# A change to a kernel

A Trainium2 kernel in raw Bass. Each change is traced through the code before it is run; then its result is given, and at the end why.

## The inputs

From the reference program:

~~~python
kernel_name = 'mk_adaln_d1_jaxref_r8_6d157e'
~~~

The reference program's inputs, by name, type and shape:

~~~text
L0_attn_x: float32 [2, 1024, 128]
L0_attn_Wk: float32 [128, 128]
L0_attn_Wq: float32 [128, 128]
L0_attn_Wv: float32 [128, 128]
L0_attn_Wo: float32 [128, 128]
L0_attn_bo: float32 [128]
L0_attn_kln_w: float32 [8]
L0_attn_kln_b: float32 [8]
L0_attn_qln_w: float32 [8]
L0_attn_qln_b: float32 [8]
L0_ffn_router_w: float32 [128, 8]
L0_ffn_w1: float32 [8, 128, 512]
L0_ffn_b1: float32 [8, 512]
L0_ffn_w2: float32 [8, 512, 128]
L0_ffn_b2: float32 [8, 128]
L0_c: float32 [2, 128]
L0_wmod: float32 [128, 768]
~~~

## The kernel

This version passes the check below. Parts that the changes do not touch are left out, as marked.

~~~python
from contextlib import ExitStack
import concourse.bass as bass
from concourse import mybir
F32 = mybir.dt.float32
BF16 = mybir.dt.bfloat16
I32 = mybir.dt.int32
U32 = mybir.dt.uint32
ALU = mybir.AluOpType
ACT = mybir.ActivationFunctionType
AX = mybir.AxisListType
P = 128
EPS = 1e-5
NEG = -1e30
FAR = 1e6
# ... lines 15 to 19 left out
def adaln_block(nc, x, Wk, Wq, Wv, Wo, bo, kln_w, kln_b, qln_w, qln_b,
                router_w, w1, b1, w2, b2, c, wmod, out):
    B, T, D = x.shape
    HD = kln_w.shape[0]
    H = D // HD
    E = router_w.shape[1]
    F = w1.shape[2]
    FC = F // P
    NT = T // P
    TT = B * NT
    CAP = B * T // E
    NS = E * CAP
    SPE = CAP // P
    NP = H // 2
    SCALE = 1.0 / float(HD) ** 0.5
    XW = D + 4
    assert D == P and HD == 8 and E == 8 and NT == 8 and T * 4 == 8 * 512
# ... lines 37 to 44 left out
    ROUNDS = ([(0, p, ALL_QUERIES, 0, NT) for p in range(NP)]
              + [(1, p, FIRST_HALF, 0, NT // 2) for p in range(NP)]
              + [(1, p, SECOND_HALF, NT // 2, NT // 2) for p in range(NP)])
    NR = len(ROUNDS)
    NU = [len(r[2]) for r in ROUNDS]
    FIRST = [sum(NU[:r]) for r in range(NR + 1)]
    WHERE = [(r, u) for r in range(NR) for u in range(NU[r])]
    TOTAL = len(WHERE)
# ... lines 53 to 59 left out
    STAGES = TT // 4
    STEPS = ["turn", "project", "modulate", "turn_h", "logits", "counts"]
    ORDER = [(0, "turn"), (1, "turn"), (0, "project"), (0, "modulate"), (0, "turn_h"), (0, "logits"),
             (0, "counts"), (1, "project"), (1, "modulate"), (1, "turn_h"), (1, "logits"), (1, "counts"),
             (2, "turn"), (2, "project"), (2, "modulate"), (2, "turn_h"), (2, "logits"), (2, "counts")]
    ORDER += [(3, step) for step in STEPS]
    ON_PE = [step for step in ORDER if step[1] != "modulate"]
    SIDE = {(0, 2): ("parts", 0), (0, 6): ("parts", 1), (1, 2): ("parts", 2), (1, 6): ("parts", 3),
            (2, 2): ("rows", 0), (3, 2): ("bias", 0), (3, 6): ("bias", 1)}
    for item, at in zip(ORDER, ((9, 0), (16, 0), (16, 1), (16, 2), (17, 2), (17, 4), (18, 0), (18, 3), (19, 0),
                                (19, 4), (19, 6), (20, 2), (20, 5), (21, 0), (21, 1), (22, 2), (22, 4), (23, 0))):
        SIDE[at] = item
# ... lines 72 to 78 stand in the diff
            return ctx.enter_context(nc.sbuf_tensor(name, shape, dt))
        def ps(name, shape):
            return ctx.enter_context(nc.psum_tensor(name, shape, F32))
        def sem(name):
            return ctx.enter_context(nc.semaphore(name))
        psS = [ps("psS0", [P, 2, 512]), ps("psS1", [P, 2, 512])]
        psO = [ps("psO0", [P, 512]), ps("psO1", [P, 512])]
        psN = ps("psN", [P, 512])
        psM = ps("psM", [P, 512])
        ident = sb("ident", [P, P])
        onesb = sb("onesb", [P, P], BF16)
        upper = sb("upper", [P, P], BF16)
        e8 = sb("e8", [HD, P])
        mask = sb("mask", [P, T])
        desc8 = sb("desc8", [P, NT, E])
        tokid = sb("tokid", [P, TT])
        zeros = sb("zeros", [P, XW * SPE])
        epsc = sb("epsc", [P, 1])
        warm = sb("warm", [P, 1])
        xt = sb("xt", [P, TT, D])
        wst = sb("wst", [P, 2, D])
        wmean = sb("wmean", [P, 2 * H])
        wcen = sb("wcen", [P, 2, D])
        wqk = sb("wqk", [P, 2, D])
        wv = sb("wv", [P, D])
        wo = sb("wo", [P, D])
        bob = sb("bob", [P, D])
        lnr = sb("lnr", [4, HD])
        lnb = sb("lnb", [1, 4, HD])
        crow = sb("crow", [B, D])
        wm = sb("wm", [P, 6 * D])
        rw = sb("rw", [P, E])
        b1r = sb("b1r", [E, F])
        cT = sb("cT", [P, B])
        silu = sb("silu", [P, 3, B])
        silub = sb("silub", [P, B, P])
        sT = sb("sT", [P, B])
# ... lines 116 to 119 left out
        modr = sb("modr", [P, B, 4, D])
        gsign = sb("gsign", [P, B, 2, D])
# ... lines 122 to 125 left out
        flag = sb("flag", [1, 1], I32)
# ... lines 127 to 129 left out
        xn = sb("xn", [P, NT, D])
        hT = sb("hT", [P, T])
# ... lines 132 to 135 left out
        qkn = sb("qkn", [P, NT, 2, D])
        qkf = sb("qkf", [P, 2, 512])
        res = sb("res", [P, 2, 512])
        parts = sb("parts", [P, 2, 3, T], BF16)
        stack = [sb(f"stack{b}", [P, 2, NP, T], BF16) for b in range(B)]
        qz = sb("qz", [P, 2, 2, T], BF16)
# ... lines 142 to 144 left out
        mparts = parts[:, :, :, :].rearrange("p a n t -> p (a n t)")[0:H, 0:3 * T].rearrange("p (n t) -> p n t", n=3)
# ... lines 146 to 151 left out
        attn = sb("attn", [P, NT, D])
        attnT = sb("attnT", [P, T])
        h2 = sb("h2", [P, NT, XW])
# ... lines 155 to 157 left out
        oh = sb("oh", [P, STAGES, 4, E], BF16)
        ohs32 = sb("ohs32", [P, 3, E])
        ohsum = sb("ohsum", [P, 3, E], BF16)
        slot = sb("slot", [P, TT], U32)
# ... lines 162 to 174 stand in the diff
        l_x = [sem(f"l_x{b}") for b in range(B)]
        l_qkv = sem("l_qkv")
        l_late = sem("l_late")
        l_ffn = sem("l_ffn")
# ... lines 179 to 207 left out
        k_st = [sem(f"k_st{b}") for b in range(B)]
# ... lines 209 to 220 left out
        q_z = sem("q_z")
        st_d = [sem(f"st_d{b}") for b in range(B)]
# ... lines 223 to 229 left out
        m_d = [sem(f"m_d{b}") for b in range(B)]
        s_mm = sem("s_mm")
        s_exp = sem("s_exp")
        s_mask = sem("s_mask")
        s_pv = sem("s_pv")
        o_cp = sem("o_cp")
        o_mm = sem("o_mm")
# ... lines 237 to 247 stand in the diff
        h_mm = sem("h_mm")
        h_a = sem("h_a")
# ... lines 250 to 263 stand in the diff
                order = (Q_PART, K_PART)[a]
                for g in range(2):
                    for n in range(TERMS):
                        if order[n] == part:
                            at = 64 * g + HD * n
                            engine.dma_start(stack[b][at:at + HD, a, :, :],
                                             parts[64 * g:64 * g + 64, a, part, :]).then_inc(placed, 16)
        @block.sync
        def _(sp):
            sp.dma_start(crow[:, :], c).then_inc(l_small, 16)
            sp.dma_start(xt[:, 0:NT, :], x[0].rearrange("(t p) d -> p t d", p=P)).then_inc(l_x[0], 16)
            for n, v in enumerate((qln_w, qln_b, kln_w, kln_b)):
                sp.dma_start(lnr[n:n + 1, :], v.rearrange("(a s) -> a s", a=1)).then_inc(l_small, 16)
            sp.dma_start(b1r[:, :], b1).then_inc(l_small, 16)
            sp.dma_start(wm[:, :], wmod).then_inc(l_wm, 16)
            for n, w in enumerate((Wq, Wk)):
                sp.dma_start(wst[:, n, :], w).then_inc(l_qkv, 16)
            sp.dma_start(wv[:, :], Wv).then_inc(l_qkv, 16)
            for n, v in enumerate((qln_w, qln_b, kln_w, kln_b)):
                sp.dma_start(lnb[:, n, :], v.rearrange("(a s) -> a s", a=1)).then_inc(l_late, 16)
            for b in range(1, B):
                sp.dma_start(xt[:, b * NT:(b + 1) * NT, :],
                             x[b].rearrange("(t p) d -> p t d", p=P)).then_inc(l_x[b], 16)
            sp.dma_start(wo[:, :], Wo).then_inc(l_late, 16)
            sp.dma_start(bob[:, :], bo.partition_broadcast(P)).then_inc(l_late, 16)
            sp.dma_start(rw[:, :], router_w).then_inc(l_late, 16)
            def stack_shift(b):
                sp.wait_ge(m_p, 3 * (b + 1))
                for g in range(2):
                    for n in range(3):
                        at = 64 * g + KM + n
                        sp.dma_start(stack[b][at:at + 1, 0, :, :],
                                     mparts[NP * g:NP * g + NP, n, :]).then_inc(m_d[b], 16)
            sp.wait_ge(k_st[0], 1)
            sp.wait_ge(q_r, 4)
            stack_part(sp, 0, 0, st_d[0])
            sp.wait_ge(q_2, 4)
# ... lines 301 to 310 stand in the diff
            sp.dma_start(b2b[:, :, :].rearrange("p e d -> p (e d)"),
                         b2.rearrange("e d -> (e d)").partition_broadcast(P)).then_inc(l_b2, 16)
            sp.wait_ge(k_st[1], 1)
            sp.wait_ge(b_3, 4)
            for part in range(3):
                stack_part(sp, 1, part, st_d[1])
            with sp.If(general != 0):
                stack_shift(1)
# ... lines 319 to 336 stand in the diff
            def link(ins):
                chain[0] += 1
                ins.then_inc(g_ch, 1)
                pool.wait_ge(g_ch, chain[0])
            def fill_stack(b):
                for a, value in enumerate((0.0, BF16_ONES)):
                    ins = nc.gpsimd.memset(stack[b][:, a, :, :].rearrange("p h t -> p (h t)").bitcast(F32), value)
                ins.then_inc(k_st[b], 1)
            link(nc.gpsimd.memset(ident[:, :], 0.0))
            nc.gpsimd.affine_select(out=ident[:, :], in_=ident[:, :], compare_op=ALU.not_equal, fill=1.0, base=0,
# ... lines 347 to 353 left out
            nc.gpsimd.memset(zeros[:, :], 0.0).then_inc(k_pool, 1)
            nc.gpsimd.memset(onesb[:, :], 1.0).then_inc(k_pool, 1)
# ... lines 356 to 359 left out
            nc.gpsimd.affine_select(out=upper[:, :], in_=onesb[:, 0:P], compare_op=ALU.is_ge, fill=0.0, base=0,
                                    pattern=[[1, P]], channel_multiplier=-1).then_inc(v_set, 1)
            link(nc.gpsimd.memset(mask[:, :], 0.0))
            nc.gpsimd.affine_select(out=mask[:, T - P:T], in_=mask[:, T - P:T], compare_op=ALU.is_ge, fill=NEG,
# ... lines 364 to 368 left out
            def third_parts():
                for n in range(4):
                    half, a = divmod(n, 2)
                    pool.wait_ge(q_2, n + 1)
                    nc.gpsimd.tensor_tensor(parts[:, a, 2, 512 * half:512 * half + 512], res[:, n % 2, :],
                                            parts[:, a, 1, 512 * half:512 * half + 512],
                                            ALU.subtract).then_inc(q_3, 1)
            def scatter(t):
                stage = t // 4
# ... lines 378 to 385 stand in the diff
                sent = 0
                for n in range(TOTAL):
                    r, u = WHERE[n]
                    if masked(n):
# ... lines 390 to 394 left out
                                ins = nc.gpsimd.affine_select(
                                    out=v, in_=v, compare_op=ALU.is_ge, fill=0.0, base=0,
                                    pattern=[[0, 2], [1, P]], channel_multiplier=-1)
                            at += count * P
# ... lines 399 to 405 stand in the diff
                return sent
            third_parts()
            pool.wait_ge(q_3, 4)
            stack_part(pool, 0, 2, st_g)
            stack_part(pool, 0, 1, st_g, sides=(1,))
            fill_stack(1)
# ... lines 412 to 426 stand in the diff
            nc.scalar.activation(silu[:, 0, :], cT[:, :], ACT.Exp, scale=-1.0).then_inc(c_exp, 1)
            def token_std(count, tiles):
                act.wait_ge(n_mv, count)
# ... lines 430 to 432 left out
            token_std(1, slice(0, NT))
            act.wait_ge(c_modc, 1)
            def router_exp(stage):
                act.wait_ge(t_l, stage + 1)
                tiles = slice(4 * (stage % 2), 4 * (stage % 2) + 4)
                nc.scalar.activation(rt[:, 1, tiles, :], rt[:, 0, tiles, :], ACT.Exp).then_inc(t_e, 1)
            def modulate(b, half, src):
# ... lines 440 to 443 left out
                nc.scalar.activation(hT[:, 512 * half:512 * half + 512], src[:, :], ACT.Identity,
                                     bias=modc[:, 0, b:b + 1], scale=modc[:, 1, b:b + 1]).then_inc(n_h, 1)
            def squares(b):
                for n in range(4):
# ... lines 448 to 450 left out
                    nc.scalar.activation(sq[:, n % 2, :], psS[n // 2][:, n % 2, :],
# ... lines 452 to 456 left out
                nc.scalar.activation(std[:, :], var[:, :, :].rearrange("p a c -> p (a c)"), ACT.Sqrt,
                                     bias=epsc[:, :], scale=1.0 / HD).then_inc(q_std, 1)
            def copy_v(b, src):
                for n in range(2):
                    act.wait_ge(v_mm, 2 * b + n + 1)
                    t0 = b * NT + 4 * n
                    nc.scalar.activation(v9[:, t0:t0 + 4, :, 0:HD],
                                         src[n][:, :].rearrange("p (t h s) -> p t h s", t=4, h=H),
                                         ACT.Copy).then_inc(v_cp, 1)
            def second(n):
                half, a = divmod(n, 2)
                act.wait_ge(q_r, n + 1)
                nc.scalar.activation(parts[:, a, 1, 512 * half:512 * half + 512], res[:, n % 2, :],
                                     ACT.Copy).then_inc(q_2, 1)
            for half in range(2):
                modulate(0, half, (psN, psM)[half])
            token_std(2, slice(0, NT))
            squares(0)
            copy_v(0, psO)
            for n in range(4):
# ... lines 477 to 480 left out
                nc.scalar.activation(qkf[:, n % 2, :], (psN, psM)[n % 2][:, :], ACT.Identity,
                                     bias=lncol[:, 2 * a + 1:2 * a + 2],
                                     scale=lncol[:, 2 * a:2 * a + 1]).then_inc(q_f, 1)
                if n >= 1:
                    second(n - 1)
                if n == 3:
                    modulate(1, 0, psO[0])
            second(3)
            modulate(1, 1, psO[1])
# ... lines 490 to 492 left out
            copy_v(1, (psN, psM))
            act.wait_ge(c_mr, 1)
            for b in range(B):
                ins = nc.scalar.activation(modr[:, b, :, :].rearrange("p a d -> p (a d)"), psO[b][:, :], ACT.Copy)
            ins.then_inc(c_mc, 1)
            for n in range(TOTAL):
                w = width(n)
                act.wait_ge(s_mm, n + 1)
                if n >= NPB:
                    act.wait_ge(s_pv, n - NPB + 1)
                nc.scalar.activation(pbuf[n % NPB][:, :, 0:w], psS[n % 2][:, :, 0:w], ACT.Exp).then_inc(s_exp, 1)
                if WHERE[n] in ROUTER_EXP:
                    router_exp(ROUTER_EXP[WHERE[n]])
            act.wait_ge(a_ch, 1)
            nc.scalar.activation(warm[:, :], epsc[:, :], ACT.Sqrt).then_inc(a_ch, 1)
            token_std(3, slice(4, NT))
# ... lines 509 to 529 stand in the diff
            V = nc.vector
            def link(ins):
                chain[0] += 1
                ins.then_inc(v_ch, 1)
                dve.wait_ge(v_ch, chain[0])
            def rsqrt(v, scale, a, y, t, r):
                link(V.tensor_scalar(a, v, scale, EPS, ALU.mult, ALU.add))
                link(V.tensor_scalar(t.bitcast(I32), a.bitcast(I32), 1, None, ALU.arith_shift_right))
                link(V.tensor_scalar(y.bitcast(I32), t.bitcast(I32), -1.0, float(0x5f3759df), ALU.mult, ALU.add))
                for i in range(3):
                    link(V.tensor_tensor(t, y, y, ALU.mult))
                    link(V.scalar_tensor_tensor(out=t, in0=a, scalar=-0.5, in1=t, op0=ALU.mult, op1=ALU.mult))
                    link(V.scalar_tensor_tensor(out=(r if i == 2 else y), in0=t, scalar=1.5, in1=y,
                                                op0=ALU.add, op1=ALU.mult))
# ... lines 544 to 558 left out
            def normalised(b, half):
                for t in range(4 * half, 4 * half + 4):
                    ins = V.tensor_scalar(xn[:, t, :], xt[:, b * NT + t, :], mv[:, t, 0:1], nw[:, 3, t:t + 1],
                                          ALU.subtract, ALU.mult)
# ... lines 563 to 567 left out
            V.tensor_copy(cT[:, :], psM[:, 0:B]).then_inc(c_cp, 1)
            V.tensor_copy(lnT[:, :], psM[0:HD, 4:8])
            V.tensor_copy(b1c[:, :, :].rearrange("p c e -> p (c e)"), psM[:, 32:32 + FC * E]).then_inc(c_cp, 1)
# ... lines 571 to 575 left out
            V.tensor_tensor(sT[:, :], cT[:, :], silu[:, 2, :], ALU.mult).then_inc(c_silu, 1)
# ... lines 577 to 583 left out
            V.tensor_copy(lncol[:, 2:4], psM[:, 74:76]).then_inc(c_modc, 1)
# ... lines 585 to 599 left out
            def sums(b):
                for n in range(4):
                    dve.wait_ge(q_sq, 4 * b + n + 1)
                    V.tensor_reduce(var[:, n, :].rearrange("p (c h) -> p c h", h=NP),
                                    sq[:, n % 2, :].rearrange("p (c s h) -> p c h s", s=HD, h=NP),
                                    AX.X, ALU.add).then_inc(q_var, 1)
                dve.wait_ge(q_std, b + 1)
                link(V.reciprocal(rstd[:, :], std[:, :]))
            def scaled(n, src):
                V.tensor_tensor(
                    qkn[:, 2 * n:2 * n + 2, :, :].rearrange("p t a (g s h) -> p (t a g) s h", g=2, s=HD),
                    src.rearrange("p (c s h) -> p c s h", s=HD, h=NP),
                    rstd[:, 64 * n:64 * n + 64].rearrange("p (c o h) -> p c o h", o=1, h=NP).to_broadcast(
                        [P, 8, HD, NP]), ALU.mult).then_inc(q_n, 1)
# ... lines 614 to 642 left out
            V.tensor_reduce(bsum[:, 2:4], bprod[:, 4:6, :], AX.X, ALU.add).then_inc(c_bs, 1)
# ... lines 644 to 660 left out
            V.tensor_scalar(flag[:, :], bsum[:, 6:7], 1.0, None, ALU.add).then_inc(c_fl, 1)
            def split(n):
# ... lines 663 to 669 left out
                V.tensor_scalar(qkf[:, n % 2, :], psM[:, :], lncol[:, 2 * a:2 * a + 1],
                                lncol[:, 2 * a + 1:2 * a + 2], ALU.mult, ALU.add).then_inc(b_v, 1)
# ... lines 672 to 706 left out
            def lay_q(r):
# ... lines 708 to 713 left out
                if r >= 2:
                    dve.wait_ge(s_mm, FIRST[r - 1])
                cols = slice(t0 * P, (t0 + count) * P)
                V.tensor_copy(qz[0:64, r % 2, 0, cols], stack[b][0:64, 0, p, cols])
                V.tensor_copy(qz[64:128, r % 2, 1, cols], stack[b][64:128, 0, p, cols]).then_inc(q_z, 1)
# ... lines 719 to 723 left out
            def maxima(b):
# ... lines 725 to 741 left out
                for half in range(2):
# ... lines 743 to 749 left out
                    V.tensor_scalar(negm[:, 512 * half:512 * half + 512],
                                    (psN, psM)[half][0:H, :], -1.0, None, ALU.mult).then_inc(m_cp, 1)
# ... lines 752 to 761 left out
            def copy_sums(r):
# ... lines 763 to 767 left out
                V.tensor_copy(ots[:, r % 2, cols], psO[r % 2][:, cols]).then_inc(o_cp, 1)
            def divide(r):
# ... lines 770 to 778 left out
                V.tensor_tensor(attn[:, tiles, 2 * HD * p:2 * HD * (p + 1)].rearrange("p t (g s) -> p t g s", g=2),
                                v[:, :, :, 0:HD],
                                rl[:, r % 2, tiles, :].rearrange("p t (g o) -> p t g o", o=1).to_broadcast(
                                    [P, count, 2, HD]), ALU.mult).then_inc(o_n, 1)
            def router(stage, step):
# ... lines 784 to 788 left out
                if step != "modulate":
                    dve.wait_ge(t_pe, ON_PE.index((stage, step)) + 1)
                if step in ("turn", "turn_h"):
                    V.tensor_copy(attnT[:, P * h0:P * h0 + 512], psM[:, :]).then_inc(t_v, 1)
                if step == "project":
                    xs = xt[:, t0:t0 + 4, :].rearrange("p t d -> p (t d)")
                    V.tensor_tensor(xs, xs, psM[:, :], ALU.add).then_inc(t_v, 1)
                    dve.wait_ge(t_v, index + 1)
                    tile_stats(lambda t: xt[:, t0 + t - h0, :], range(h0, h0 + 4))
                    if stage == STAGES - 1:
# ... lines 799 to 801 left out
                if step == "modulate":
                    if stage >= 2:
                        dve.wait_ge(d_d[stage - 2], 16 * 4)
                    for t in range(4):
                        ins = V.scalar_tensor_tensor(out=h2[:, h0 + t, 0:D], in0=xt[:, t0 + t, :],
                                                     scalar=mv[:, h0 + t, 0:1], in1=modr[:, b, 2, :],
                                                     op0=ALU.subtract, op1=ALU.mult)
                    link(ins)
                    for t in range(h0, h0 + 4):
                        V.scalar_tensor_tensor(out=h2[:, t, 0:D], in0=h2[:, t, 0:D], scalar=nw[:, 3, t:t + 1],
                                               in1=modr[:, b, 1, :], op0=ALU.mult, op1=ALU.add)
                    link(V.memset(h2[:, tiles, D:XW], 0.0))
                    V.tensor_scalar(h2[:, tiles, D], tokid[:, t0:t0 + 4], 1.0, None, ALU.add).then_inc(t_v, 1)
                if step == "logits":
                    lg = psM[:, 0:4 * E].rearrange("p (t e) -> p t e", e=E)
                    link(V.tensor_reduce(ro[:, 0, tiles], lg, AX.X, ALU.max))
                    V.tensor_tensor(rt[:, 0, tiles, :], lg,
                                    ro[:, 0, tiles].rearrange("p (t o) -> p t o", o=1).to_broadcast([P, 4, E]),
                                    ALU.subtract).then_inc(t_l, 1)
                    dve.wait_ge(t_l, stage + 1)
                    link(V.scalar_tensor_tensor(out=rt[:, 2, tiles, :], in0=rt[:, 0, tiles, :], scalar=0.0,
                                                in1=desc8[:, tiles, :], op0=ALU.is_ge, op1=ALU.mult))
                    link(V.tensor_reduce(ro[:, 1, tiles], rt[:, 2, tiles, :], AX.X, ALU.max))
                    V.tensor_tensor(oh[:, stage, :, :], desc8[:, tiles, :],
                                    ro[:, 1, tiles].rearrange("p (t o) -> p t o", o=1).to_broadcast([P, 4, E]),
                                    ALU.is_equal).then_inc(t_v, 1)
                    if stage + 1 < STAGES:
                        dve.wait_ge(t_v, index + 1)
                        link(V.tensor_reduce(ohs32[:, stage, :], oh[:, stage, :, :].rearrange("p t e -> p e t"),
                                             AX.X, ALU.add))
# ... lines 832 to 838 stand in the diff
                    link(V.tensor_reduce(ro[:, 2, tiles], rt[:, 1, tiles, :], AX.X, ALU.add))
                    V.reciprocal(ro[:, 3, tiles], ro[:, 2, tiles])
                    link(V.tensor_tensor(rt[:, 3, tiles, :], cnt, oh[:, stage, :, :], ALU.mult))
                    link(V.tensor_reduce(ro[:, 4, tiles], rt[:, 3, tiles, :], AX.X, ALU.add))
                    link(V.tensor_scalar(ro[:, 5, tiles], ro[:, 4, tiles], float(CAP), None, ALU.is_le))
                    V.tensor_copy(h2[:, tiles, D + 1 + b], ro[:, 3, tiles])
                    link(V.scalar_tensor_tensor(out=ro[:, 6, tiles], in0=ro[:, 1, tiles], scalar=-float(CAP),
                                                in1=ro[:, 4, tiles], op0=ALU.mult, op1=ALU.add))
                    link(V.scalar_tensor_tensor(out=ro[:, 7, tiles], in0=ro[:, 5, tiles], scalar=-FAR,
                                                in1=ro[:, 6, tiles], op0=ALU.mult, op1=ALU.add))
# ... lines 849 to 855 stand in the diff
            lay_q(1)
            def side(r, units):
                for u in units:
                    kind, k = SIDE.get((r, u), (None, 0))
                    if kind == "parts":
                        split(k)
                    elif kind == "rows":
                        mod_rows()
                    elif kind == "bias":
                        add_bias(k)
                    elif kind is not None:
                        router(kind, k)
            for r in range(NR):
# ... lines 869 to 876 left out
                if r == NP - 1:
                    with dve.If(general != 0):
                        maxima(1)
                    lay_q(NP)
                if not short and r != NP - 2 and r + 2 < NR:
                    lay_q(r + 2)
                copy_sums(r)
# ... lines 884 to 931 stand in the diff
            pe.wait_ge(k_pool, K_POOL)
            pe.wait_ge(l_small, 96)
            T_.transpose(psM[:, 0:B], crow[:, :], ident[0:B, 0:B])
            T_.transpose(psM[0:HD, 4:8], lnr[:, :], ident[0:4, 0:4])
            for f in range(FC):
                ins = T_.transpose(psM[:, 32 + E * f:32 + E * f + E],
                                   b1r[:, :].rearrange("e (p c) -> e c p", c=FC)[:, f, :], ident[0:E, 0:E])
# ... lines 939 to 942 left out
            for a in range(2):
                T_.matmul(psM[:, 64 + B * a:64 + B * a + B], wm[:, D * a:D * a + D], sT[:, :], start=True, stop=True)
            T_.matmul(psM[:, 72:76], e8[:, :], lnT[:, :], start=True, stop=True).then_inc(c_mod, 1)
            pe.wait_ge(n_xn, 1)
            for t in range(4):
                ins = T_.transpose(psN[:, P * t:P * t + P], xn[:, t, :], ident[:, :])
# ... lines 949 to 951 left out
            for t in range(4):
                ins = T_.transpose(psM[:, P * t:P * t + P], xn[:, 4 + t, :], ident[:, :])
            ins.then_inc(n_T, 1)
            def project_qk(dst, t0):
                for t in range(2):
                    at = (t0 + t) * P
                    ins = T_.matmul(dst[:, 256 * t:256 * t + 256], hT[:, at:at + P],
                                    wqk[:, :, :].rearrange("p a d -> p (a d)"), start=True, stop=True)
                return ins
            def project_v(dst, t0):
                for t in range(4):
                    at = (t0 + t) * P
                    ins = T_.matmul(dst[:, P * t:P * t + P], hT[:, at:at + P], wv[:, :], start=True, stop=True)
                return ins
            def transpose_qk(dst, half, a):
# ... lines 967 to 970 left out
            for half in range(2):
                pe.wait_ge(n_h, half + 1)
                for n in range(2 * half, 2 * half + 2):
                    project_qk(psS[n // 2][:, n % 2, :], 2 * n).then_inc(q_mm, 1)
            for half in range(2):
                project_v(psO[half], 4 * half).then_inc(v_mm, 1)
            for n in range(4):
# ... lines 978 to 983 left out
                transpose_qk((psN, psM)[n % 2], half, a).then_inc(q_T, 1)
# ... lines 985 to 991 left out
            for half in range(2):
                pe.wait_ge(n_h, 3 + half)
                for n in range(2 * half, 2 * half + 2):
                    project_qk(psS[n // 2][:, n % 2, :], 2 * n).then_inc(q_mm, 1)
            for half in range(2):
                pe.wait_ge(q_f, 3 + half)
                project_v((psN, psM)[half], 4 * half).then_inc(v_mm, 1)
# ... lines 999 to 1002 left out
            def transpose_parts(n):
# ... lines 1004 to 1009 left out
                transpose_qk(psM, half, a).then_inc(b_pe, 1)
# ... lines 1011 to 1044 left out
            def scores(n):
# ... lines 1046 to 1051 left out
                if u == 0:
                    pe.wait_ge(q_z, r + 1)
# ... lines 1054 to 1060 left out
                ins.then_inc(s_mm, 1)
            def values(n):
# ... lines 1063 to 1074 left out
                for j, i0, cnt in units[u]:
                    for par in range(2):
# ... lines 1077 to 1080 left out
                        for g in range(2):
# ... lines 1082 to 1084 left out
                            dst = psO[r % 2][r0:r0 + HD + 1, tiles[0] // 2 * P:(tiles[0] // 2 + k) * P]
# ... lines 1086 to 1091 left out
            def to_tokens(n):
# ... lines 1093 to 1098 left out
                for i in range(t0 // 2, (t0 + count) // 2):
                    ins = T_.transpose(psN[:, P * i:P * i + P], ots[:, n % 2, P * i:P * i + P], ident[:, :])
                ins.then_inc(o_mm, 1)
            def router(stage, step):
                if step == "modulate":
                    return
                b = stage // 2
                h0 = 4 * (stage % 2)
                index = ORDER.index((stage, step))
# ... lines 1108 to 1111 left out
                if step in ("turn", "turn_h"):
                    src = attn if step == "turn" else h2
                    if step == "turn":
                        pe.wait_ge(o_n, (NP, NP, 2 * NP, 3 * NP)[stage])
                    for t in range(4):
                        ins = T_.transpose(psM[:, P * t:P * t + P], src[:, h0 + t, 0:D], ident[:, :])
                if step == "project":
                    pe.wait_ge(c_modc, 2)
                    for t in range(4):
                        at = (h0 + t) * P
                        ins = T_.matmul(psM[:, P * t:P * t + P], attnT[:, at:at + P], wog[:, b, :],
                                        start=True, stop=True)
                if step == "logits":
                    for t in range(4):
                        at = (h0 + t) * P
                        ins = T_.matmul(psM[:, E * t:E * t + E], h2T[:, at:at + P], rw[:, :],
                                        start=True, stop=True)
                if step == "counts":
                    pe.wait_ge(v_set, 2)
                    counts = psM[:, 64:64 + 4 * E]
# ... lines 1132 to 1137 stand in the diff
                    for t in range(3):
# ... lines 1139 to 1147 stand in the diff
            scores(1)
            for n in range(-1, TOTAL):
                if n + 3 == FIRST[NP]:
                    with pe.If(general != 0):
                        maxima(1)
                if 2 <= n + 3 < TOTAL:
# ... lines 1154 to 1158 left out
                kind, k = SIDE.get((r, u), (None, 0))
                if kind == "parts":
                    transpose_parts(k)
                elif kind not in (None, "rows", "bias"):
                    router(kind, k)
                if r and u == TOKEN_UNIT[NU[r]]:
                    to_tokens(r - 1)
# ... lines 1166 to 1215 stand in the diff
def kernel(**inputs):
    import numpy as _np
    import concourse.bacc as _bacc
    from concourse import mybir as _mybir
# ... lines 1220 to 1222 left out
    for name in _INS:
        a = _np.ascontiguousarray(inputs[name])
        arrays[f"in_{name}"] = a
        args.append(nc.dram_tensor(f"in_{name}", a.shape, _mybir.dt.from_np(a.dtype), kind="ExternalInput").ap())
    shape = inputs["L0_attn_x"].shape
    args.append(nc.dram_tensor("out_0", shape, _mybir.dt.float32, kind="ExternalOutput").ap())
# ... lines 1229 to 1231 left out
~~~

## The check

Each version is built for the chip and then run in the instruction-level simulator with its race detector on. The run must end, and the outputs must be finite and agree with the reference within bounds. A version can fail by a data race, a semaphore race, a deadlock, NaN or inf, wrong values, a read of memory that it has not written, or a refusal by the build. The simulator fills memory that was never written with NaN and refuses most reads of bytes that still belong to an earlier tile.

## Change 1, to the kernel above

~~~diff
--- before.py
+++ after.py
@@ -72,7 +72,12 @@
     assert B == 2 and NT == 8 and STAGES == 4 and len(set(SIDE)) == len(SIDE)
     ROUTER_EXP = {(18, 1): 0, (20, 3): 1, (23, 1): 2}
     SCATTERS = {18: 3, 19: 1, 20: 3, 21: 1, 23: 4}
+    UNITS = [(half, e) for half in range(SPE) for e in range(E)]
+    GROUP = E // 2
+    NY = 4
+    assert SPE == 2
     xs_dram = nc.dram_tensor("dispatched", [NS, XW], F32, kind="Internal").ap()
+    xl_dram = nc.dram_tensor("dispatched_last", [NS, XW], F32, kind="Internal").ap()
     out_rows = out.rearrange("b t d -> (b t) d")
     with ExitStack() as ctx:
         def sb(name, shape, dt=F32):
@@ -162,13 +167,17 @@
         w12 = stack[0][:, :, :, :].rearrange("p a h t -> p (a h t)").bitcast(F32)
         w1s = w12[:, 0:E * F].rearrange("p (e f) -> p e f", e=E)
         w2s = w12[:, E * F:2 * E * F].rearrange("p (e f) -> p e f", e=E)
-        xe = sb("xe", [P, E, SPE, XW])
-        back = sb("back", [P, E, SPE], U32)
-        none = sb("none", [P, E, SPE])
-        xeT = sb("xeT", [P, 2, CAP])
-        hid = qkn[:, :, :, :].rearrange("p t a d -> p (t a d)").rearrange("p (b f c) -> p b f c", b=2, f=FC)
-        ye = sb("ye", [P, 2, SPE, D])
-        yw = gsign
+        xe = sb("xe", [P, SPE, E, XW])
+        xl = stack[1][:, :, :, :].rearrange("p a h t -> p (a h t)").bitcast(F32)[:, 0:SPE * E * XW].rearrange(
+            "p (s e w) -> p s e w", s=SPE, e=E)
+        back = sb("back", [P, SPE, E], U32)
+        none = sb("none", [P, SPE, E])
+        few = sb("few", [1, 2, E])
+        late = sb("late", [1, 1], I32)
+        xeT = sb("xeT", [P, 2, P])
+        hid = qkn[:, :, :, :].rearrange("p t a d -> p (t a d)")[:, 0:2 * FC * P].rearrange("p (b f c) -> p b f c", b=2, f=FC)
+        ye = sb("ye", [P, NY, D])
+        yw = gsign[:, :, :, :].rearrange("p b i d -> p (b i) d")
         b2b = xn
         l_small = sem("l_small")
         l_wm = sem("l_wm")
@@ -237,11 +246,15 @@
         o_n = sem("o_n")
         t_pe = sem("t_pe")
         t_v = sem("t_v")
+        t_s = sem("t_s")
         t_l = sem("t_l")
         t_e = sem("t_e")
         z_d = sem("z_d")
         d_d = [sem(f"d_d{r}") for r in range(STAGES)]
-        x_d = [sem(f"x_d{i}") for i in range(E)]
+        x_d = [sem(f"x_d{i}") for i in range(2 * SPE)]
+        x_l = [sem(f"x_l{i}") for i in range(2 * SPE)]
+        x_s = [sem(f"x_s{i}") for i in range(SPE)]
+        c_f2 = sem("c_f2")
         x_i = sem("x_i")
         x_T = sem("x_T")
         x_cp = sem("x_cp")
@@ -250,14 +263,14 @@
         h_v = sem("h_v")
         y_mm = sem("y_mm")
         y_cp = sem("y_cp")
-        y_d = [sem(f"y_d{i}") for i in range(2)]
+        y_d = [sem(f"y_d{i}") for i in range(NY)]
         w_a = sem("w_a")
         f_o = sem("f_o")
         K_POOL = 4
         block = ctx.enter_context(nc.Block())
-        def read_flag(engine):
-            register = engine.alloc_register("general")
-            engine.reg_load(register, flag[0:1, 0:1])
+        def read_flag(engine, word, name):
+            register = engine.alloc_register(name)
+            engine.reg_load(register, word[0:1, 0:1])
             return engine.snap(register)
         def stack_part(engine, b, part, placed, sides=(0, 1)):
             for a in sides:
@@ -301,10 +314,11 @@
             stack_part(sp, 0, 1, st_d[0], sides=(0,))
             sp.wait_ge(k_pool, K_POOL)
             for e in range(E):
-                sp.dma_start(xs_dram[e * CAP:(e + 1) * CAP, :].rearrange("(p t) w -> p (t w)", p=P),
-                             zeros[:, :]).then_inc(z_d, 16)
+                for rows in (xs_dram, xl_dram):
+                    sp.dma_start(rows[e * CAP:(e + 1) * CAP, :].rearrange("(p t) w -> p (t w)", p=P),
+                                 zeros[:, :]).then_inc(z_d, 16)
             sp.wait_ge(c_fl, 1)
-            general = read_flag(sp)
+            general = read_flag(sp, flag, "general")
             with sp.If(general != 0):
                 stack_shift(0)
             sp.wait_ge(n_T, 4)
@@ -319,18 +333,34 @@
             sp.wait_ge(s_mm, FIRST[NP])
             sp.dma_start(w1s[:, :, :], w1.rearrange("e d f -> d e f")).then_inc(l_ffn, 16)
             sp.dma_start(w2s[:, :, :], w2.rearrange("e (p c) d -> p e (c d)", c=FC)).then_inc(l_ffn, 16)
-            for r in range(STAGES):
+            def write_result(r):
                 sp.wait_ge(t_v, ORDER.index((r, "project")) + 1)
                 b, t0 = divmod(4 * r, NT)
                 sp.dma_start(out[b].rearrange("(t p) d -> p t d", p=P)[:, t0:t0 + 4, :],
                              xt[:, 4 * r:4 * r + 4, :]).then_inc(f_o, 16)
-            for r in range(STAGES):
+            def read_rows(rows, into, half, done):
+                for g in range(2):
+                    experts = slice(GROUP * g, GROUP * (g + 1))
+                    sp.dma_start(into[:, half, experts, :], rows.rearrange(
+                        "(e s p) w -> p s e w", s=SPE, p=P)[:, half, experts, :]).then_inc(done[2 * half + g], 16)
+            for r in range(STAGES - 1):
+                write_result(r)
+            for r in range(STAGES - 1):
                 sp.wait_ge(d_d[r], 16 * 4)
-            for e in range(E):
-                sp.dma_start(xe[:, e, :, :], xs_dram[e * CAP:(e + 1) * CAP, :].rearrange(
-                    "(t p) w -> p t w", p=P)).then_inc(x_d[e], 16)
-            for i in range(2):
-                sp.wait_ge(y_d[i], 16 * SPE * E // 2)
+            for half in range(SPE):
+                read_rows(xs_dram, xe, half, x_d)
+            sp.wait_ge(s_mm, TOTAL)
+            sp.wait_ge(q_z, NR)
+            sp.wait_ge(c_f2, 1)
+            wait_for_last = read_flag(sp, late, "late")
+            write_result(STAGES - 1)
+            with sp.If(wait_for_last != 0):
+                sp.wait_ge(d_d[STAGES - 1], 16 * 4)
+                read_rows(xl_dram, xl, 0, x_l)
+            sp.wait_ge(d_d[STAGES - 1], 16 * 4)
+            read_rows(xl_dram, xl, 1, x_l)
+            for i in range(NY):
+                sp.wait_ge(y_d[i], 16 * len(UNITS) // NY)
         @block.gpsimd
         def _(pool):
             chain = [0]
@@ -378,8 +408,8 @@
                 if t % 4 == 0:
                     pool.wait_ge(t_v, ORDER.index((stage, "counts")) + 1)
                 nc.gpsimd.indirect_dma_start(
-                    out=xs_dram[:, :], out_offset=bass.IndirectOffsetOnAxis(
-                        ap=slot[:, t:t + 1], axis=0),
+                    out=(xl_dram if stage == STAGES - 1 else xs_dram)[:, :],
+                    out_offset=bass.IndirectOffsetOnAxis(ap=slot[:, t:t + 1], axis=0),
                     in_=h2[:, t % NT, :], in_offset=None, bounds_check=NS - 1,
                     oob_is_err=False).then_inc(d_d[stage], 16)
             def mask_units():
@@ -399,7 +429,7 @@
                         ins.then_inc(s_mask, 1)
                     if u == NU[r] - 1 and r in SCATTERS:
                         if sent == 0:
-                            pool.wait_ge(z_d, 16 * E)
+                            pool.wait_ge(z_d, 16 * 2 * E)
                         for t in range(sent, sent + SCATTERS[r]):
                             scatter(t)
                         sent += SCATTERS[r]
@@ -412,15 +442,14 @@
             for t in range(mask_units(), TT):
                 scatter(t)
             pool.wait_ge(f_o, 16 * STAGES)
-            for e in range(E):
-                pool.wait_ge(x_i, e + 1)
-                pool.wait_ge(y_cp, e + 1)
-                for t in range(SPE):
-                    nc.gpsimd.indirect_dma_start(
-                        out=out_rows, out_offset=bass.IndirectOffsetOnAxis(
-                            ap=back[:, e, t:t + 1], axis=0),
-                        in_=ye[:, e % 2, t, :], in_offset=None, bounds_check=B * T - 1,
-                        oob_is_err=False, compute_op=ALU.add).then_inc(y_d[e % 2], 16)
+            for n, (half, e) in enumerate(UNITS):
+                pool.wait_ge(x_i, n // GROUP + 1)
+                pool.wait_ge(y_cp, n + 1)
+                nc.gpsimd.indirect_dma_start(
+                    out=out_rows, out_offset=bass.IndirectOffsetOnAxis(
+                        ap=back[:, half, e:e + 1], axis=0),
+                    in_=ye[:, n % NY, :], in_offset=None, bounds_check=B * T - 1,
+                    oob_is_err=False, compute_op=ALU.add).then_inc(y_d[n % NY], 16)
         @block.scalar
         def _(act):
             act.wait_ge(c_cp, 1)
@@ -509,21 +538,19 @@
             act.wait_ge(a_ch, 2)
             nc.scalar.activation(warm[:, :], epsc[:, :], ACT.Exp).then_inc(a_ch, 1)
             router_exp(STAGES - 1)
-            for e in range(E):
-                act.wait_ge(h_mm, 2 * e + 1)
-                if e >= 2:
-                    act.wait_ge(y_mm, e - 1)
+            for n, (half, e) in enumerate(UNITS):
+                act.wait_ge(x_i, n // GROUP + 1)
+                if n >= NY:
+                    act.wait_ge(y_cp, n - NY + 1)
+                nc.scalar.activation(yw[:, n % NY, :], modr[:, 0, 3, :], ACT.Copy,
+                                     scale=xe[:, half, e, D + 1:D + 2]).then_inc(w_a, 1)
+                act.wait_ge(h_mm, 2 * n + 1)
+                if n >= 2:
+                    act.wait_ge(y_mm, n - 1)
                 for f in range(2):
-                    ins = nc.scalar.activation(hid[:, e % 2, f, :],
-                                               psS[e % 2][:, 0, CAP * f:CAP * f + CAP], ACT.Relu,
+                    ins = nc.scalar.activation(hid[:, n % 2, f, :], psS[n % 2][:, 0, P * f:P * f + P], ACT.Relu,
                                                bias=b1c[:, f, e:e + 1])
                 ins.then_inc(h_a, 1)
-                if e >= 2:
-                    act.wait_ge(y_cp, e - 1)
-                for t in range(SPE):
-                    ins = nc.scalar.activation(yw[:, e % 2, t, :], modr[:, 0, 3, :], ACT.Copy,
-                                               scale=xe[:, e, t, D + 1:D + 2])
-                ins.then_inc(w_a, 1)
         @block.vector
         def _(dve):
             chain = [0]
@@ -832,7 +859,12 @@
                         if stage:
                             link(V.tensor_tensor(ohs32[:, stage, :], ohs32[:, stage, :], ohs32[:, stage - 1, :],
                                                  ALU.add))
-                        link(V.tensor_copy(ohsum[:, stage, :], ohs32[:, stage, :]))
+                        V.tensor_copy(ohsum[:, stage, :], ohs32[:, stage, :]).then_inc(t_s, 1)
+                if step == "counts" and stage == STAGES - 2:
+                    link(V.tensor_scalar(few[:, 0, :], psM[0:1, 128:128 + E], -1.0, None, ALU.mult))
+                    link(V.tensor_reduce(few[:, 1, 0:1], few[:, 0, :], AX.X, ALU.max))
+                    link(V.tensor_scalar(few[:, 1, 1:2], few[:, 1, 0:1], -float(P), -1.0, ALU.is_le, ALU.mult))
+                    V.tensor_scalar(late[:, :], few[:, 1, 1:2], 1.0, None, ALU.add).then_inc(c_f2, 1)
                 if step == "counts":
                     dve.wait_ge(t_e, stage + 1)
                     cnt = psM[:, 64:64 + 4 * E].rearrange("p (t e) -> p t e", e=E)
@@ -849,7 +881,7 @@
                     V.tensor_scalar(slot[:, t0:t0 + 4], ro[:, 7, tiles], FAR + E * CAP - 1, None,
                                     ALU.add).then_inc(t_v, 1)
             dve.wait_ge(c_fl, 1)
-            general = read_flag(dve)
+            general = read_flag(dve, flag, "general")
             with dve.If(general != 0):
                 maxima(0)
             lay_q(0)
@@ -884,48 +916,64 @@
             divide(NR - 1)
             for step in STEPS:
                 router(STAGES - 1, step)
-            def take(e):
-                dve.wait_ge(x_d[e], 16)
-                link(V.tensor_scalar(none[:, e, :], xe[:, e, :, D], 0.0, FAR, ALU.is_le, ALU.mult))
-                V.scalar_tensor_tensor(out=back[:, e, :], in0=xe[:, e, :, D], scalar=-1.0, in1=none[:, e, :],
-                                       op0=ALU.add, op1=ALU.max).then_inc(x_i, 1)
-                dve.wait_ge(x_T, e + 1)
-                if e >= 2:
-                    dve.wait_ge(h_mm, 2 * (e - 1))
-                V.tensor_copy(xeT[:, e % 2, :], psO[e % 2][:, 0:CAP]).then_inc(x_cp, 1)
-            def finish(e):
-                dve.wait_ge(y_mm, e + 1)
-                if e == 0:
+            def add_last(group):
+                half, g = divmod(group, 2)
+                experts = slice(GROUP * g, GROUP * (g + 1))
+                dve.wait_ge(x_l[group], 16)
+                V.tensor_tensor(xe[:, half, experts, :], xe[:, half, experts, :], xl[:, half, experts, :],
+                                ALU.add).then_inc(x_s[half], 1)
+                dve.wait_ge(x_s[half], g + 1)
+            def number(group):
+                half, g = divmod(group, 2)
+                experts = slice(GROUP * g, GROUP * (g + 1))
+                dve.wait_ge(x_d[group], 16)
+                if half == 1:
+                    add_last(group)
+                link(V.tensor_scalar(none[:, half, experts], xe[:, half, experts, D], 0.0, FAR, ALU.is_le, ALU.mult))
+                V.scalar_tensor_tensor(out=back[:, half, experts], in0=xe[:, half, experts, D], scalar=-1.0,
+                                       in1=none[:, half, experts], op0=ALU.add, op1=ALU.max).then_inc(x_i, 1)
+            def take(n):
+                if n % GROUP == 0:
+                    number(n // GROUP)
+                dve.wait_ge(x_T, n + 1)
+                if n >= 2:
+                    dve.wait_ge(h_mm, 2 * (n - 1))
+                V.tensor_copy(xeT[:, n % 2, :], psO[n % 2][:, 0:P]).then_inc(x_cp, 1)
+            def finish(n):
+                half, e = UNITS[n]
+                dve.wait_ge(y_mm, n + 1)
+                if n == 0:
                     dve.wait_ge(l_b2, 16)
-                if e >= 2:
-                    dve.wait_ge(y_d[e % 2], 16 * SPE * (e // 2))
-                link(V.tensor_tensor(ye[:, e % 2, :, :],
-                                     (psN, psM)[e % 2][:, 0:SPE * D].rearrange("p (t d) -> p t d", t=SPE),
-                                     b2b[:, e:e + 1, :].to_broadcast([P, SPE, D]), ALU.add))
-                V.tensor_tensor(ye[:, e % 2, :, :], ye[:, e % 2, :, :], yw[:, e % 2, :, :],
-                                ALU.mult).then_inc(y_cp, 1)
-            def factors(e):
-                dve.wait_ge(w_a, e + 1)
-                for t in range(SPE):
-                    ins = V.scalar_tensor_tensor(out=yw[:, e % 2, t, :], in0=modr[:, 1, 3, :],
-                                                 scalar=xe[:, e, t, D + 2:D + 3], in1=yw[:, e % 2, t, :],
-                                                 op0=ALU.mult, op1=ALU.add)
-                link(ins)
+                if n >= NY:
+                    dve.wait_ge(y_d[n % NY], 16 * (n // NY))
+                link(V.tensor_tensor(ye[:, n % NY, :], (psN, psM)[n % 2][:, 0:D], b2b[:, e, :], ALU.add))
+                V.tensor_tensor(ye[:, n % NY, :], ye[:, n % NY, :], yw[:, n % NY, :], ALU.mult).then_inc(y_cp, 1)
+            def factor(n):
+                half, e = UNITS[n]
+                dve.wait_ge(w_a, n + 1)
+                link(V.scalar_tensor_tensor(out=yw[:, n % NY, :], in0=modr[:, 1, 3, :],
+                                            scalar=xe[:, half, e, D + 2:D + 3], in1=yw[:, n % NY, :],
+                                            op0=ALU.mult, op1=ALU.add))
+            wait_for_last = read_flag(dve, late, "late")
+            with dve.If(wait_for_last != 0):
+                for group in range(2):
+                    dve.wait_ge(x_d[group], 16)
+                    add_last(group)
             take(0)
-            for e in range(E):
-                if e + 1 < E:
-                    take(e + 1)
-                dve.wait_ge(h_mm, 2 * e + 2)
-                if e >= 2:
-                    dve.wait_ge(y_mm, e - 1)
+            for n, (half, e) in enumerate(UNITS):
+                if n + 1 < len(UNITS):
+                    take(n + 1)
+                dve.wait_ge(h_mm, 2 * n + 2)
+                if n >= 2:
+                    dve.wait_ge(y_mm, n - 1)
                 for f in range(2, 4):
-                    ins = V.tensor_scalar(hid[:, e % 2, f, :], psS[e % 2][:, 1, CAP * (f - 2):CAP * (f - 1)],
+                    ins = V.tensor_scalar(hid[:, n % 2, f, :], psS[n % 2][:, 0, P * f:P * f + P],
                                           b1c[:, f, e:e + 1], 0.0, ALU.add, ALU.max)
                 ins.then_inc(h_v, 1)
-                factors(e)
-                if e >= 1:
-                    finish(e - 1)
-            finish(E - 1)
+                factor(n)
+                if n >= 1:
+                    finish(n - 1)
+            finish(len(UNITS) - 1)
         @block.tensor
         def _(pe):
             T_ = nc.tensor
@@ -1132,6 +1180,7 @@
                     T_.matmul(counts, upper[:, :], oh[:, stage, :, :].rearrange("p t e -> p (t e)"),
                               start=True, stop=False, skip_group_check=True)
                     if stage:
+                        pe.wait_ge(t_s, stage)
                         T_.matmul(counts, onesb[:, :],
                                   ohsum[:, stage - 1:stage, :].to_broadcast([P, 4, E]),
                                   start=False, stop=False, skip_group_check=True)
@@ -1139,9 +1188,12 @@
                         ins = T_.matmul(psM[:, 64 + E * (t + 1):64 + 4 * E], onesb[:, :],
                                         oh[:, stage, t:t + 1, :].to_broadcast([P, 3 - t, E]), start=False,
                                         stop=t == 2, skip_group_check=True)
+                    if stage == STAGES - 2:
+                        pe.wait_ge(t_s, stage + 1)
+                        ins = T_.matmul(psM[:, 128:128 + E], onesb[:, :], ohsum[:, stage, :], start=True, stop=True)
                 ins.then_inc(t_pe, 1)
             pe.wait_ge(c_fl, 1)
-            general = read_flag(pe)
+            general = read_flag(pe, flag, "general")
             with pe.If(general != 0):
                 maxima(0)
             scores(0)
@@ -1166,50 +1218,49 @@
             to_tokens(NR - 1)
             for step in STEPS:
                 router(STAGES - 1, step)
-            def rows_T(e):
-                pe.wait_ge(x_d[e], 16)
-                if e < 2:
+            def rows_T(n):
+                half, e = UNITS[n]
+                pe.wait_ge(x_i, n // GROUP + 1)
+                if n < 2:
                     pe.wait_ge(o_cp, NR)
                 else:
-                    pe.wait_ge(x_cp, e - 1)
-                for t in range(SPE):
-                    ins = T_.transpose(psO[e % 2][:, P * t:P * t + P], xe[:, e, t, 0:D], ident[:, :])
-                ins.then_inc(x_T, 1)
-            def hidden(e):
-                pe.wait_ge(x_cp, e + 1)
-                if e < 2:
+                    pe.wait_ge(x_cp, n - 1)
+                T_.transpose(psO[n % 2][:, 0:P], xe[:, half, e, 0:D], ident[:, :]).then_inc(x_T, 1)
+            def hidden(n):
+                e = UNITS[n][1]
+                pe.wait_ge(x_cp, n + 1)
+                if n < 2:
                     pe.wait_ge(s_exp, TOTAL)
                 else:
-                    pe.wait_ge(h_a, e - 1)
-                    pe.wait_ge(h_v, e - 1)
+                    pe.wait_ge(h_a, n - 1)
+                    pe.wait_ge(h_v, n - 1)
                 w1v = w1s[:, e, :].rearrange("d (p c) -> d c p", c=FC)
                 for f in range(FC):
-                    ins = T_.matmul(psS[e % 2][:, f // 2, CAP * (f % 2):CAP * (f % 2) + CAP], w1v[:, f, :],
-                                    xeT[:, e % 2, :], start=True, stop=True)
+                    ins = T_.matmul(psS[n % 2][:, 0, P * f:P * f + P], w1v[:, f, :], xeT[:, n % 2, :],
+                                    start=True, stop=True)
                     if f % 2:
                         ins.then_inc(h_mm, 1)
-            def outputs(e):
-                pe.wait_ge(h_a, e + 1)
-                pe.wait_ge(h_v, e + 1)
-                if e < 2:
+            def outputs(n):
+                e = UNITS[n][1]
+                pe.wait_ge(h_a, n + 1)
+                pe.wait_ge(h_v, n + 1)
+                if n < 2:
                     pe.wait_ge(t_v, len(ORDER))
                 else:
-                    pe.wait_ge(y_cp, e - 1)
-                dst = (psN, psM)[e % 2]
-                for t in range(SPE):
-                    for f in range(FC):
-                        ins = T_.matmul(dst[:, D * t:D * t + D], hid[:, e % 2, f, P * t:P * t + P],
-                                        w2s[:, e, D * f:D * f + D], start=(f == 0), stop=(f == FC - 1))
+                    pe.wait_ge(y_cp, n - 1)
+                for f in range(FC):
+                    ins = T_.matmul((psN, psM)[n % 2][:, 0:D], hid[:, n % 2, f, :], w2s[:, e, D * f:D * f + D],
+                                    start=(f == 0), stop=(f == FC - 1))
                 ins.then_inc(y_mm, 1)
             rows_T(0)
             pe.wait_ge(l_ffn, 32)
-            for e in range(E):
-                if e + 1 < E:
-                    rows_T(e + 1)
-                hidden(e)
-                if e >= 1:
-                    outputs(e - 1)
-            outputs(E - 1)
+            for n in range(len(UNITS)):
+                if n + 1 < len(UNITS):
+                    rows_T(n + 1)
+                hidden(n)
+                if n >= 1:
+                    outputs(n - 1)
+            outputs(len(UNITS) - 1)
 _INS = ["L0_attn_x", "L0_attn_Wk", "L0_attn_Wq", "L0_attn_Wv", "L0_attn_Wo", "L0_attn_bo", "L0_attn_kln_w",
         "L0_attn_kln_b", "L0_attn_qln_w", "L0_attn_qln_b", "L0_ffn_router_w", "L0_ffn_w1", "L0_ffn_b1",
         "L0_ffn_w2", "L0_ffn_b2", "L0_c", "L0_wmod"]
~~~

### Trace

1. Hunks in order.
- `UNITS` (16 pairs of half and expert), `GROUP` = 4, `NY` = 4, new DRAM `xl_dram`.
- `xe`, `back`, `none` become [P, SPE, E, ...]; `xl` aliases `stack[1]`; new `few`, `late`; `xeT`, `hid`, `ye`, `yw` reshaped.
- New semaphores `t_s`, `x_l`, `x_s`, `c_f2`; `x_d` and `y_d` have 4 each; `read_flag` takes a word and a name.
- SP zeroes both DRAM tensors (`z_d`), reads `xe` early, reads `late`, reads `xl`.
- Pool scatters stage 3 into `xl_dram`, waits `z_d` 256, issues one accumulating scatter per unit.
- ACT expert loop per unit: `yw` first, then `hid` from `psS[n % 2][:, 0, ...]`.
- DVE: `t_s`, computing `late` from `psM[0:1, 128:136]`, `add_last`, `number`, `take`, `finish`, `factor`.
- PE: waits on `t_s`, one new matmul into `psM`, and `rows_T`, `hidden`, `outputs` per unit.

2. Sizes. T = 1024, B = 2, TT = 16, CAP = 256, SPE = 2, NS = 2048, XW = 132. The old `hidden` indexes `f // 2` over two banks, so FC = 4. `stack[1]` holds 2·4·1024 bf16 = 4096 fp32 per partition; `xl` needs 2·8·132 = 2112. `hid` takes 1024 of the 2048 words of `qkn`. `yw` is [P, 4, D], matching `NY`. No growth in SBUF of note.

3. PSUM banks in the expert loop. `psS[i]` is [P, 2, 512] fp32, so index 0 is one 2 KiB bank and index 1 the next. Before the change PE wrote `psS[e % 2][:, f // 2, ...]`: f = 0, 1 in the first bank, read by ACT, and f = 2, 3 in the second, read by DVE from `psS[e % 2][:, 1, ...]`. After it, PE writes `psS[n % 2][:, 0, P * f:P * f + P]` for f = 0 to 3, columns 0 to 511 of one bank, all 128 partitions.

4. Is ACT's read of that bank ordered against PE's remaining writes? `hidden(0)` has `if f % 2: ins.then_inc(h_mm, 1)`, so `h_mm` reaches 1 after f = 1 and 2 after f = 3. ACT waits `act.wait_ge(h_mm, 2 * n + 1)`, which is 1 for n = 0, then reads columns 0 to 255. PE's matmuls for f = 2, 3 follow with no wait and write columns 256 to 511 of the same bank. ACT's other waits at n = 0 are `x_i` ≥ 1 only, raised by DVE before `hidden(0)` can start. For n = 7 the wait is 15, for n = 15 it is 31, always the middle of the unit; `y_mm` ≥ n − 1 is met by `outputs(n - 2)`, which PE issues before `hidden(n)`. Nothing holds ACT until f = 3 has finished.

5. Is ACT's read ordered against DVE's read? DVE waits `dve.wait_ge(h_mm, 2 * n + 2)` and reads columns 256 to 511 of the same bank. It does not wait on `h_a`; its `w_a` wait comes later in `factor(n)`, and `w_a` is now raised before ACT's reads anyway. ACT does not wait on `h_v`. The Trainium skill, page "PSUM — Partial Sum Buffer", states that two engines on one bank and quadrant at once collide, disjoint columns and reads against reads included. Both pairs, PE write with ACT read and ACT read with DVE read, are unordered on every unit from n = 0. This is a PSUM bank conflict.

6. The new matmul `psM[:, 128:128 + E]` with `start=True` at stage 2. It follows the `stop` matmul of the counts group in PE order. The same PSUM page states that a first matmul clears the written-bits of the bank and leaves the data, so columns 64 to 95 keep their counts. `t_pe` now rides on this last matmul, and DVE reads both ranges after `dve.wait_ge(t_pe, ...)`. Later groups in `psM` begin with `start=True`. Closed by the `t_pe` wait.

7. `t_s`. DVE raises it at "logits" for stages 0, 1, 2, values 1, 2, 3. PE waits 1 at stage 1, 2 then 3 at stage 2, 3 at stage 3. Each is raised in a "logits" step, which precedes "counts" in `ORDER`. The removed `link` guarded DVE's own later reads of `ohsum`, and the printed DVE lines have none. These waits can all be met.

8. `late`. `few[:, 0, :]` is minus the per-expert total over stages 0 to 2; the max is minus the smallest total; `is_le` −128 times −1 plus 1 gives 0 when every expert has at least 128 tokens, otherwise 1. With 0, stage 3 ranks exceed 128 and land only in half 1. SP reads it after `sp.wait_ge(c_f2, 1)`. DVE's `read_flag(dve, late, "late")` has no `c_f2` wait of its own, but many `link` waits on later DVE instructions, in the rest of "counts" and all of stage 3, lie between write and load. That ordering holds through `v_ch`.

9. `xs_dram` and `xl_dram`. 16 zeroing DMAs give `z_d` = 256, which `pool.wait_ge(z_d, 16 * 2 * E)` matches. Stage 3 is tiles 12 to 15, scattered after `mask_units` has sent 3+1+3+1+4 = 12. SP reads `xs_dram` after `d_d[0..2]` ≥ 64 and `xl_dram` after `d_d[3]` ≥ 64. A slot is filled in one tensor and zero in the other, so the sum in `add_last` restores the row. Row index `(e s p)` matches the old `(t p)` within an expert.

10. `xl` over `stack[1]`. The printed readers are `lay_q`, which raises `q_z`, and presumably `scores`, whose operand lines are left out. SP waits `s_mm` ≥ TOTAL and `q_z` ≥ NR before either `read_rows(xl_dram, ...)`. The printed readers are covered by those two waits.

11. `x_s`, `x_i`, `x_d`, `x_l`. Each `x_d[i]` and `x_l[i]` has one DMA. `x_s[0]` reaches 1, 2 inside the `If`; `x_s[1]` reaches 1, 2 in `number(2)`, `number(3)`. `x_i` reaches 1 to 4 in `take(0)`, `take(4)`, `take(8)`, `take(12)`. PE's `rows_T(4)` needs `x_i` ≥ 2; DVE runs `take(4)` at the top of trip 3, after trip 2, which needs `hidden(2)`, `w_a` ≥ 3 and `y_mm` ≥ 2, all issued before `rows_T(4)`. No cycle there.

12. `yw`, `ye`, `y_d`. ACT writes slot n % 4 after `y_cp` ≥ n − 3, that is `finish(n - 4)`. `finish(4)` waits `y_d[0]` ≥ 16, `finish(15)` waits `y_d[3]` ≥ 48, with one DMA in flight per semaphore. The final wait is 16·16 // 4 = 64, four DMAs each. Accumulating scatters into `out_rows` name distinct tokens across units, and follow `f_o` ≥ 64. The counts agree.

13. Weighing. Steps 6 to 12 close on printed waits. Steps 4 and 5 leave unordered accesses by three engines to the first bank of `psS[n % 2]`, present in the synchronisation on every schedule and first met at unit 0, when ACT reads after `h_mm` ≥ 1 while PE still writes f = 2, 3. The bytes are disjoint, so the finding depends on the detector judging by bank. The forecast is a data race of the PSUM bank kind.

Verdict before the run: it fails with a data race (chance of passing: 14 in 100).

### Result

The version failed with a data race.

~~~text
PsumBankConflict: PSUM bank conflict (core 0): Activation READ(psS0) and the earlier PE WRITE(psS0) both use PSUM bank 0, partitions 0-31, and nothing orders them: the earlier instruction is PE instruction #1333 and engine Activation is only synchronized with PE instructions through #1331.
Prior Instruction I-5809 :  PE Matmult out=[dt.float32@psS0_set+384:[[1024, 128], [1, 128]]] in=[dt.float32@xeT_set:[[256, 128], [1, 128]], dt.float32@stack0_set+3:[[8192, 128], [4, 128]]] start_tensor_calc=True stop_tensor_calc=True tile_size=(128, 128) tile_position=(0, 0)  update:S[h_mm]++1
Current Instruction I-1147 : ACT Activation wait:S[h_mm]>=1 out=[dt.float32@qkn_set:[[2048, 128], [1, 128]]] in=[dt.float32@psS0_set:[[1024, 128], [1, 128]], dt.float32@b1c_set:[[32, 128], [1, 1]], 1, 0] func=ActivationFunctionType.Relu 
~~~

## Trying a fix

Steps 4 and 5 found this. PE #1333 is f = 3 of `hidden(0)` at `psS0_set+384`; ACT's read synchronises only through #1331, f = 1. Restoring f = 2, 3 and DVE's reads to the second bank separates both unordered pairs, for each `psS[n % 2]`.

~~~diff
--- before.py
+++ after.py
@@ -968,5 +968,5 @@
                     dve.wait_ge(y_mm, n - 1)
                 for f in range(2, 4):
-                    ins = V.tensor_scalar(hid[:, n % 2, f, :], psS[n % 2][:, 0, P * f:P * f + P],
+                    ins = V.tensor_scalar(hid[:, n % 2, f, :], psS[n % 2][:, 1, P * (f - 2):P * (f - 1)],
                                           b1c[:, f, e:e + 1], 0.0, ALU.add, ALU.max)
                 ins.then_inc(h_v, 1)
@@ -1237,5 +1237,5 @@
                 w1v = w1s[:, e, :].rearrange("d (p c) -> d c p", c=FC)
                 for f in range(FC):
-                    ins = T_.matmul(psS[n % 2][:, 0, P * f:P * f + P], w1v[:, f, :], xeT[:, n % 2, :],
+                    ins = T_.matmul(psS[n % 2][:, f // 2, P * (f % 2):P * (f % 2) + P], w1v[:, f, :], xeT[:, n % 2, :],
                                     start=True, stop=True)
                     if f % 2:
~~~

ACT then reads only the first bank after f = 0, 1, and DVE only the second after f = 2, 3. Reuse stays guarded by `h_a`, `h_v` and, at first, `s_exp`. No count or allocation changes. The remaining risk is a fault hidden behind this one, in the aliasing of `stack[1]` or `gsign`, or in the conditional wait for stage 3; the printed waits appear to cover these. Chance of passing: 82 in 100.

The patched version passed the check.

The run confirms that with f = 2, 3 in the second bank the simulator reports nothing on any unit; the patched version was not run on a chip. Both hunks ran together, so neither is proven alone. The patch cures the fault: ACT's bank is complete at its wait and DVE reads another. It gives up only the packing of four chunks into one bank. The conditional path for stage 3 is not shown to have been taken.

## Why change 1 failed

The rule that decides the case is in the Trainium skill, page "PSUM — Partial Sum Buffer": two engines are kept apart per bank and quadrant, not per address. The passing kernel had the same half-way increment of `h_mm`, and `f // 2` protected it by sending f = 2, 3 to the second bank.

A chip can meet the fault too, where the accesses overlap in time: that page reports a collision error and wrong read data even at disjoint columns (not run here).

The trace in hindsight. Step 4 decided it. Step 2 miscounts `stack[1]`: H = 128 / 8 = 16 gives NP = 8, so it holds 2·8·1024 bf16 = 8192 fp32 words per partition, not 4096, as the row step of 8192 on the same-shaped `stack0_set` in the message shows; the 2112 words of `xl` fit either way. The doubt in step 13, whether the detector judges by bank, is settled: it does. The second pair of step 5, ACT read against DVE read, was not reported, and the patched version lacks it. Step 10 rested on the left-out operands of `scores`. Step 8 argued the order of DVE's load of `late` from later `link` waits; the patched version keeps those lines, which shows only that the simulator accepts them.

To carry over. When a change moves outputs within PSUM, recompute the bank and quadrants of every chunk. Then check that any two accesses by different engines to one bank and quadrant, reads against reads included, are ordered one way or the other, even where their columns are disjoint.
